# A change to a kernel

A Trainium2 kernel in raw Bass. Each change is traced through the code before it is run; then its result is given, and at the end why.

## The inputs

From the reference program:

~~~python
kernel_name = 'mk_adj_resnorm_d4_adj_r2_917f06'
~~~

The reference program's inputs, by name, type and shape:

~~~text
x: float32 [2048, 64]
adj: float32 [2048, 2048]
L0_gnn_W: float32 [128, 64]
L0_gnn_b: float32 [64]
L1_gnn_t: float32 [1]
L1_gnn_B: float32 [64, 64]
L1_gnn_W1: float32 [65, 128]
L1_gnn_b1: float32 [128]
L1_gnn_W2: float32 [128, 64]
L1_gnn_b2: float32 [64]
L2_gnn_weight: float32 [64, 64]
L2_gnn_bias: float32 [64]
L3_gnn_kernel: float32 [64, 64]
L3_gnn_bias: float32 [64]
~~~

## The kernel

This version passes the check below. Parts that the changes do not touch are left out, as marked.

~~~python
from contextlib import ExitStack
import numpy as np
import concourse.bass as bass
from concourse import mybir
ALU = mybir.AluOpType
ACT = mybir.ActivationFunctionType
AX_X = mybir.AxisListType.X
F32 = mybir.dt.float32
F16 = mybir.dt.float16
BF16 = mybir.dt.bfloat16
I32 = mybir.dt.int32
I16 = mybir.dt.int16
U16 = mybir.dt.uint16
RMAX = bass.bass_isa.ReduceOp.max
P = 128
QD = 32
NQ = P // QD
CW = 512
# ... lines 19 to 30 left out
def gnn_kernel(nc, x, adj, wpack, cpack, out):
    N, D = x.shape
    NB = N // P
    NE = N // CW
    NR = NB // NE
# ... lines 36 to 39 left out
    CR, CTOT = column_ranges(CCOLS)
    PART_SCALE = [None, 4096.0, 4096.0, 16384.0]
    SUM_SCALE = [None, 1 / 4096.0, 2.0 ** (127 - NEIGHBOURS) / 4096.0, 1 / 16384.0]
    with ExitStack() as ctx:
# ... lines 44 to 47 left out
        def sem(name):
            return ctx.enter_context(nc.semaphore(name))
        stage = sb("stage", [P, SLOTS, NQ, QROWS], F32)
        AT = sb("AT", [P, NB, NE, CW], BF16)
        WT = sb("WT", [P, NE, NB, CW], I16)
        XP = sb("XP", [P, 2, NB, 2 * D], F16)
        X = sb("X", [P, NB, D], F32)
        Z = sb("Z", [P, NB, D], F32)
        XB = sb("XB", [P, NB, D], F32)
        weights = sb("weights", [P, WTOT], F32)
        cb = sb("cb", [P, CTOT], BF16)
# ... lines 59 to 66 left out
        root = sb("root", [P, NE, 2, NR], F32)
        power = sb("power", [P, 2, NB], F32)
        wmean = sb("wmean", [P, len(CENTRED)], F32)
        xmean = sb("xmean", [P, NB], F32)
# ... lines 71 to 86 left out
        xs = sb("xs", [P, 8], F32)
        xt0 = diag[:].rearrange("p c n -> p (c n)").bitcast(F32).rearrange("p (k n) -> p k n", k=2)
        sumL, xtL, hid = stage[:, 0], stage[:, 2], stage[:, 3]
        psS = [psum(f"psS{i}", [P, CW], F32) for i in range(2)]
        psC = [psum(f"psC{i}", [P, CW], F32) for i in range(2)]
        psN = [psum(f"psN{i}", [P, CW], F32) for i in range(2)]
        psX = psum("psX", [P, CW], F32)
        psH = psum("psH", [P, CW], F32)
        x_loaded = sem("x_loaded")
        consts_loaded = sem("consts_loaded")
        own_weights_loaded = sem("own_weights_loaded")
        weights_loaded = sem("weights_loaded")
        filled = [sem(f"filled{i}") for i in range(ALL_SLOTS)]
        transposed = sem("transposed")
        h_bias_ready = sem("h_bias_ready")
# ... lines 102 to 107 stand in the diff
        counts_taken = sem("counts_taken")
        deg_ready = sem("deg_ready")
        deg_taken = sem("deg_taken")
# ... lines 111 to 113 left out
        sum_ready = sem("sum_ready")
# ... lines 115 to 119 left out
        z_ready = sem("z_ready")
        z_taken = sem("z_taken")
# ... lines 122 to 128 left out
        root_ready = sem("root_ready")
        x_ready = sem("x_ready")
# ... lines 131 to 135 left out
        n2_ready = sem("n2_ready")
        nroot_ready = sem("nroot_ready")
        atanh_in = sem("atanh_in")
# ... lines 139 to 145 stand in the diff
        def W(name, upto=None):
            return weights[:, WR[name][0]:WR[upto or name][1]]
        def C(name):
            return cb[:, CR[name][0]:CR[name][1]]
        def chunk(e, n=1):
            return slice(NR * e, NR * (e + n))
        def layer_chunk(l, e):
            return NE * l + e
        def parts_count(l, e):
            return 1 if l == 0 else 2 + layer_chunk(l - 1, e)
        def per_node(row):
            return row.unsqueeze(2).to_broadcast([P, row.shape[1], D])
        def per_feature(row, n=NR):
            return row.unsqueeze(1).to_broadcast([P, n, D])
        def natural(cols):
# ... lines 161 to 170 stand in the diff
        def fills_before(m):
            return sum(slot_of(k) == slot_of(m) for k in range(m))
        def slot(s):
            if s < SLOTS:
                return stage[:, s]
            flat = WT[:, s // 2].rearrange("p k n -> p (k n)").bitcast(F32)
            return flat[:, (s % 2) * N:(s % 2 + 1) * N].rearrange("p (Q j) -> p Q j", Q=NQ)
        CHAIN = NB // 2
        def chain_block(bank, k):
            return (NB - 1 if bank == 0 else CHAIN - 1) - k
# ... lines 181 to 186 stand in the diff
            def load_lower(m):
                if m >= ALL_SLOTS:
                    sp.wait_ge(transposed, m - 8 + 1 if m < 12 else m - 6 + 1)
                for q in range(NQ // 2):
                    sp.dma_start(slot(slot_of(m))[QD * q:QD * (q + 1)], ad[m, q]
# ... lines 192 to 220 stand in the diff
                pool.wait_ge(ss_ready, e + 1)
                nc.gpsimd.tensor_tensor(ssroot[:, chunk(e)], ss[:, chunk(e)], power[:, 0, 0:NR],
                                        ALU.pow).then_inc(ssroot_ready, 1)
            def var_root(l, e):
                pool.wait_ge(var_ready, layer_chunk(l, e) + 1)
                n = 2 if l == 2 else 1
                nc.gpsimd.tensor_tensor(root[:, e, 0:n], var[:, e, 0:n], power[:, 0:n, 0:NR],
                                        ALU.pow).then_inc(root_ready, 1)
            def diagonals(e):
                pool.wait_ge(deg_taken, e + 1)
                nc.gpsimd.tensor_tensor(diag[:, chunk(e)], C("paired").unsqueeze(1).to_broadcast([P, NR, P]),
                                        ndeg[:, chunk(e)].unsqueeze(2).to_broadcast([P, NR, P]), ALU.mult
                                        ).then_inc(diag_ready, 1)
            def residual(l, e):
                pool.wait_ge(x_ready, layer_chunk(l - 1, e) + 1)
                if l == 1 and e == 0:
                    pool.wait_ge(centred, 1)
                nc.gpsimd.tensor_tensor(XB[:, chunk(e)], X[:, chunk(e)], per_feature(W(f"b{l}")),
                                        ALU.add).then_inc(xb_ready, 1)
            def norm_root(h):
                pool.wait_ge(n2_ready, h + 1)
                cs = chunk(2 * h, 2)
                nc.gpsimd.tensor_tensor(nroot[:, cs], n2[:, cs], power[:, 1, 0:2 * NR], ALU.pow
                                        ).then_inc(nroot_ready, 1)
            nc.gpsimd.memset(power[:, 0], -0.5)
            nc.gpsimd.memset(v[:, :, D:D + 1], LN_EPS)
            nc.gpsimd.memset(power[:, 1], 0.5).then_inc(power_ready, 1)
# ... lines 248 to 275 stand in the diff
                var_root(3, e)
        @block.scalar
        def _(act):
            def load_upper(m):
                if m >= ALL_SLOTS:
                    act.wait_ge(transposed, m - 8 + 1 if m < 12 else m - 6 + 1)
# ... lines 282 to 287 stand in the diff
                    act.wait_ge(scale_ready, 1)
                if l == 0 and e >= 2:
                    act.wait_ge(z_ready, e - 1)
                to = xt0[:, e % 2] if l == 0 else xtL[:, e]
                scale = xs[:, 3:4] if l == 0 else SUM_SCALE[1]
                nc.scalar.activation(to, psX[:], ACT.Copy, scale=scale).then_inc(xt_taken, 1)
            def take_counts(e):
                act.wait_ge(counts_ready, e + 1)
                if e >= 2:
                    act.wait_ge(chain_ready, NB * (e - 2) + 2)
                nc.scalar.activation(cnt[:, e % 2].rearrange("p r (k h) b -> p (r k) h b", h=2), natural(psH[:]),
                                     ACT.Copy).then_inc(counts_taken, 1)
            def take_sum(l, e):
                i = layer_chunk(l, e)
                act.wait_ge(sum_ready, i + 1)
# ... lines 303 to 305 left out
                scale = xs[:, 3:4] if l == 0 else SUM_SCALE[l]
                nc.scalar.activation(to.rearrange("p (k h b) -> p k h b", h=2, b=QD), natural(sum_bank(l, e)[:]),
                                     ACT.Copy, scale=scale).then_inc(sum_taken, 1)
# ... lines 309 to 313 left out
            def take_hidden(e):
# ... lines 315 to 317 left out
                nc.scalar.activation(hid[:, e], psX[:], ACT.Tanh, bias=W("h_bias")).then_inc(hid_taken, 1)
            def squares(l, e):
                act.wait_ge(dense_taken, layer_chunk(l, e) + 1)
                nc.scalar.activation(v[:, chunk(e), 0:D], t[:, chunk(e)], ACT.Square, scale=0.125
                                     ).then_inc(square_ready, 1)
            def norm_tanh(e):
                act.wait_ge(norm_ready, e + 1)
                nc.scalar.activation(tanh[:, chunk(e)], norm[:, chunk(e)], ACT.Tanh).then_inc(tanh_ready, 1)
            def norm_squares(e):
                act.wait_ge(dense_ready, layer_chunk(3, e) + 1)
                rows = dense_bank(3, e)[:].rearrange("p (r f) -> p r f", r=NR)[:, :, D:2 * D]
                nc.scalar.activation(v[:, chunk(e), 0:D], rows, ACT.Square).then_inc(sq_ready, 1)
            def project(e):
                act.wait_ge(gain_ready, e // 2 + 1)
                rows = dense_bank(3, e)[:].rearrange("p (r f) -> p r f", r=NR)[:, :, 0:D]
                for r in range(NR):
# ... lines 334 to 345 stand in the diff
                nc.scalar.activation(logs[:, 0, cs], norm[:, cs], ACT.Ln, bias=1.0, scale=1.0)
# ... lines 347 to 372 stand in the diff
                    take_xt(1, 1)
                    take_hidden(1)
            for n in range(CHAIN_IN_SUMS[3], CHAIN_LOOP):
                take_chain(n)
            take_sum(1, 0)
            take_xt(1, 2)
            take_sum(1, 1)
# ... lines 380 to 386 stand in the diff
            take_hidden(3)
            take_sum(1, 3)
            squares(1, 2)
            squares(1, 3)
            take_sum(2, 0)
            take_sum(2, 1)
            squares(2, 0)
            take_sum(2, 2)
            squares(2, 1)
# ... lines 396 to 403 stand in the diff
            take_sum(3, 1)
            norm_squares(0)
# ... lines 406 to 413 left out
            take_logs(1)
            squares(3, 0)
# ... lines 416 to 425 stand in the diff
            def step(ins):
                steps[0] += 1
                ins.then_inc(dve_step, 1)
                dve.wait_ge(dve_step, steps[0])
            def transposes(m):
                e, r = m // NR, m % NR
                dve.wait_ge(filled[slot_of(m)], 16 * NQ * (fills_before(m) + 1))
                halves = slot(slot_of(m)).rearrange("p Q j -> p (Q j)").bitcast(BF16).rearrange(
                    "p (k h c a w) -> p k h c a w", k=2, h=2, a=QD, w=2)
                to = AT[:, :, e, P * r:P * (r + 1)].rearrange("p c (k b h) -> p k c b h", k=2, h=2)
                nc.vector.transpose(to[:, :, :, :, 0], halves[:, :, 0, :, :, 1])
                nc.vector.transpose(to[:, :, :, :, 1], halves[:, :, 1, :, :, 1]).then_inc(transposed, 1)
            def split(l, e, rows, scale):
                parts = XP[:, l % 2, chunk(e)]
# ... lines 440 to 449 stand in the diff
                step(nc.vector.tensor_scalar(degp[:, cs], psH[:, cs], 1.0, 1.0, ALU.add, ALU.max))
                step(nc.vector.scalar_tensor_tensor(floor[:, cs], degp[:, cs], 1e-24, degp[:, cs], ALU.mult, ALU.mult))
                nc.vector.tensor_scalar(ndeg[:, cs], psH[:, cs], -1.0, None, ALU.mult).then_inc(deg_taken, 1)
            def activate0(e):
                rows = psN[0][:, 0:NR * D].rearrange("p (r f) -> p r f", r=NR)
                dve.wait_ge(dz_ready, e + 1)
                dve.wait_ge(dense_ready, e + 1)
                nc.vector.tensor_tensor(t[:, chunk(e)], rows, Z[:, chunk(e)], ALU.add).then_inc(dense_taken, 1)
                dve.wait_ge(dense_taken, e + 1)
                step(nc.vector.tensor_scalar(y[:], t[:, chunk(e)], 0.0, None, ALU.max))
                step(nc.vector.tensor_tensor(u[:], y[:], y[:], ALU.mult))
                step(nc.vector.tensor_reduce(ss[:, chunk(e)], u[:], AX_X, ALU.add))
                nc.vector.tensor_tensor(ss[:, chunk(e)], ss[:, chunk(e)], floor[:, chunk(e)], ALU.max
                                        ).then_inc(ss_ready, 1)
                step(nc.vector.tensor_reduce(ymean[:], y[:], AX_X, ALU.add))
                step(nc.vector.scalar_tensor_tensor(y[:], per_node(ymean[:]), -1.0 / D, y[:], ALU.mult, ALU.add))
            def combine0(e):
                te = t[:, chunk(e)]
                dve.wait_ge(ssroot_ready, e + 1)
                step(nc.vector.tensor_tensor(te, y[:], per_node(ssroot[:, chunk(e)]), ALU.mult))
                step(nc.vector.tensor_tensor(te, te, XB[:, chunk(e)], ALU.add))
                step(nc.vector.tensor_tensor(u[:], te, te, ALU.mult))
                step(nc.vector.tensor_reduce(var[:, e, 1], u[:], AX_X, ALU.add))
                nc.vector.tensor_scalar(var[:, e, 0], var[:, e, 1], 1.0 / D, LN_EPS, ALU.mult, ALU.add
                                        ).then_inc(var_ready, 1)
            def variance(l, e):
                i = layer_chunk(l, e)
                dve.wait_ge(square_ready, i - NE + 1)
                if l == 2:
                    step(nc.vector.tensor_reduce(var[:, e, 1], v[:, chunk(e), 0:D], AX_X, ALU.add))
                    nc.vector.tensor_scalar(var[:, e, 0], var[:, e, 1], LN_EPS, None, ALU.add).then_inc(var_ready, 1)
                else:
                    nc.vector.tensor_reduce(var[:, e, 0], v[:, chunk(e)], AX_X, ALU.add).then_inc(var_ready, 1)
            def normalise(l, e):
                i = layer_chunk(l, e)
# ... lines 485 to 492 stand in the diff
                rows = dense_bank(l, e)[:, 0:NR * D].rearrange("p (r f) -> p r f", r=NR)
# ... lines 494 to 500 stand in the diff
                nc.vector.tensor_scalar(norm[:, cs], norm[:, cs], 8.0, 10.0, ALU.mult, ALU.min).then_inc(norm_ready, 1)
                dve.wait_ge(norm_ready, e + 1)
# ... lines 503 to 513 stand in the diff
                dve.wait_ge(sq_ready, 2 * h + 2)
                nc.vector.tensor_reduce(n2[:, cs], v[:, cs, 0:D], AX_X, ALU.add).then_inc(n2_ready, 1)
                dve.wait_ge(n2_ready, h + 1)
                step(nc.vector.tensor_scalar(n2c[:, cs], n2[:, cs], 1.0, None, ALU.min))
                step(nc.vector.tensor_scalar(p, n2c[:, cs], 1.0 / 13, None, ALU.mult))
                for odd in (11, 9, 7, 5, 3):
                    step(nc.vector.scalar_tensor_tensor(p, p, 1.0 / odd, n2c[:, cs], ALU.add, ALU.mult))
                step(nc.vector.tensor_scalar(g, n2c[:, cs], 0.0625, None, ALU.is_ge))
            def log_in(h):
                cs = chunk(2 * h, 2)
                n, p, q = norm[:, cs], series[:, cs], inv[:, cs]
                dve.wait_ge(nroot_ready, h + 1)
                nc.vector.tensor_scalar(n, nroot[:, cs], 0.999, None, ALU.min).then_inc(atanh_in, 1)
# ... lines 527 to 530 left out
            def log_map(h):
                cs = chunk(2 * h, 2)
                p, g, q, w = series[:, cs], large[:, cs], inv[:, cs], gain[:, cs]
                dve.wait_ge(ln_ready, h + 1)
                step(nc.vector.tensor_tensor(w, logs[:, 0, cs], logs[:, 1, cs], ALU.subtract))
                step(nc.vector.scalar_tensor_tensor(w, w, 0.5, p, ALU.mult, ALU.subtract))
                step(nc.vector.tensor_tensor(w, w, g, ALU.mult))
                step(nc.vector.tensor_tensor(w, w, p, ALU.add))
                nc.vector.tensor_tensor(w, w, q, ALU.mult).then_inc(gain_ready, 1)
            def add_projected(e):
# ... lines 541 to 543 left out
                nc.vector.tensor_tensor(t[:, chunk(e)], t[:, chunk(e)], XB[:, chunk(e)], ALU.add
                                        ).then_inc(dense_taken, 1)
            dve.wait_ge(x_loaded, 16 * NQ)
# ... lines 547 to 594 stand in the diff
            normalise(1, 0)
            variance(1, 1)
            add_residual(1, 2)
            normalise(1, 1)
            variance(1, 2)
            add_residual(1, 3)
            normalise(1, 2)
            variance(1, 3)
            normalise(1, 3)
# ... lines 604 to 618 stand in the diff
            norm_in(1)
            log_in(1)
# ... lines 621 to 624 left out
            variance(3, 1)
            add_projected(2)
# ... lines 627 to 634 stand in the diff
                bank = sum_bank(l, e)[:]
                if c % NR == 0:
                    pe.wait_ge(parts_ready, parts_count(l, c // NR))
                if c == 0:
                    if l == 0 and e >= 1:
                        pe.wait_ge(sum_taken, e)
                    if l == 1 and e == 1:
                        pe.wait_ge(z_taken, NE)
                    if l == 1 and e == 2:
                        pe.wait_ge(sum_taken, NE)
                    if l == 1 and e == 3:
                        pe.wait_ge(chain_taken, CHAIN_ALL)
                    if l >= 2:
                        pe.wait_ge(sum_taken, layer_chunk(l - 1, e) + 1)
                if l == 2 and c == 0:
                    pe.wait_ge(chain_taken, NB * (e + 1))
                matrix = WT[:, e, c].bitcast(BF16) if l == 2 else AT[:, c, e]
                last = c == NB - 1 and l >= 2
                ins = nc.tensor.matmul(bank, XP[:, l % 2, c], matrix, start=(c == 0), stop=last)
                if last:
                    ins.then_inc(sum_ready, 1)
            def sums(l, e, groups):
                for g in groups:
                    for c in range(NR * g, NR * (g + 1)):
                        sum_block(l, e, c)
            def add_own(l, e):
                if l == 1:
                    pe.wait_ge(diag_ready, e + 1)
                for r in range(NR):
                    c = NR * e + r
                    ins = nc.tensor.matmul(sum_bank(l, e)[:, P * r:P * (r + 1)], XP[:, l % 2, c],
                                           diag[:, c] if l == 1 else C("paired"), start=False, stop=(r == NR - 1))
                ins.then_inc(sum_ready, 1)
            def transpose_x(l, e):
                j = NE * l + e
                if j >= 1:
                    pe.wait_ge(xt_taken, j)
                if l == 1 and e >= 1:
                    pe.wait_ge(hid_taken, e)
                pe.wait_ge(parts_ready, parts_count(l, e))
                for r in range(NR):
                    ins = nc.tensor.matmul(psX[:, P * r:P * (r + 1)], XP[:, l % 2, NR * e + r], C("ident"),
                                           start=True, stop=True)
                ins.then_inc(xt_ready, 1)
            def own_part(e):
# ... lines 680 to 689 stand in the diff
                if e >= 1:
                    pe.wait_ge(deg_taken, e)
                for k in range(NR):
                    for g in range(NQ):
# ... lines 694 to 699 stand in the diff
                    c = NR * e + r
                    ins = nc.tensor.matmul(psH[:, c:c + 1], cnt[:, e % 2, r].rearrange("p Q b -> p (Q b)"),
                                           C("each"), start=True, stop=True)
                ins.then_inc(deg_ready, 1)
# ... lines 704 to 709 stand in the diff
                    nc.tensor.matmul(acc, C(f"begin{bank}"), cnt[:, e % 2].rearrange("p r (k h) b -> p (r k) b h", h=2),
                                     start=True, stop=False)
                else:
                    nc.tensor.matmul(acc, C("past"), AT[:, c + 1, e], start=False, stop=False,
                                     skip_group_check=True)
                nc.tensor.matmul(acc, C("own"), AT[:, c, e], start=False, stop=True,
                                 skip_group_check=(k > 0)).then_inc(chain_ready, 1)
            def hidden(e):
# ... lines 718 to 720 left out
                nc.tensor.matmul(psX[:], W("W1"), xtL[:, e], start=True, stop=True).then_inc(hid_ready, 1)
            def dense(l, e):
                i = layer_chunk(l, e)
                bank = dense_bank(l, e)
                pe.wait_ge(sum_taken, i + 1)
                if l == 0:
                    pe.wait_ge(dense_taken, e) if e else pe.wait_ge(z_taken, NE)
# ... lines 728 to 746 left out
                for r in range(NR):
                    cols = slice(P * r, P * (r + 1))
                    to = bank[:, D * r:D * (r + 1)]
                    if l == 0:
                        ins = nc.tensor.matmul(to, sum0[:, e % 2, cols], W("WB"), start=True, stop=True)
                    if l == 1:
                        nc.tensor.matmul(to, hid[:, e, cols], W("W2"), start=True, stop=False)
                        ins = nc.tensor.matmul(to, sumL[:, e, cols], W("BT"), start=False, stop=True)
                    if l == 2:
                        ins = nc.tensor.matmul(to, sumL[:, e, cols], W("WL2"), start=True, stop=True)
                    if l == 3:
                        ins = nc.tensor.matmul(bank[:, 2 * D * r:2 * D * (r + 1)], sumL[:, e, cols], W("K", "I"),
                                               start=True, stop=True)
                ins.then_inc(dense_ready, 1)
            every = range(NE)
# ... lines 762 to 792 stand in the diff
            counts(e)
            sums(0, e, range(0, 2))
            degrees(e)
            sums(0, e, range(2, 4))
            add_own(0, e)
            for n in range(CHAIN_IN_SUMS[e], CHAIN_LOOP):
                chain(n)
                k = n - CHAIN_IN_SUMS[e] - 2
# ... lines 801 to 809 stand in the diff
            sums(1, 1, late)
            add_own(1, 1)
            dense(1, 0)
            hidden(2)
            for n in range(CHAIN_LOOP, CHAIN_ALL):
                chain(n)
                k = 2 * (n - CHAIN_LOOP)
                if k < 12:
                    sum_block(1, 2, k)
                    sum_block(1, 2, k + 1)
            dense(1, 1)
            transpose_x(1, 3)
            sums(1, 2, late)
            add_own(1, 2)
# ... lines 824 to 854 left out
def packed_weights(inputs):
# ... lines 856 to 861 left out
    cols = {
# ... lines 863 to 870 left out
def packed_constants():
    j1, j = np.meshgrid(np.arange(P), np.arange(P), indexing="ij")
    same = j1 // QD == j // QD
    step, top = float(P), float(P * NEIGHBOURS)
# ... lines 875 to 878 left out
    paired = j1 == (j // (2 * QD) * 2 + j % 2) * QD + j % (2 * QD) // 2
    count = 1.0 * (np.arange(P)[:, None] // QD == np.arange(QD)[None, :])
    cols = {"ident": np.eye(P), "paired": 1.0 * paired, "own": own, "past": block - own,
# ... lines 882 to 901 left out
~~~

## The check

Each version is built for the chip and then run in the instruction-level simulator with its race detector on. The run must end, and the outputs must be finite and agree with the reference within bounds. A version can fail by a data race, a semaphore race, a deadlock, NaN or inf, wrong values, a read of memory that it has not written, or a refusal by the build. The simulator fills memory that was never written with NaN and refuses most reads of bytes that still belong to an earlier tile.

## Change 1, to the kernel above

~~~diff
--- before.py
+++ after.py
@@ -102,6 +102,9 @@
         xmax_ready = sem("xmax_ready")
         xmax_all = sem("xmax_all")
         scale_ready = sem("scale_ready")
+        inverse_ready = sem("inverse_ready")
+        high_ready = sem("high_ready")
+        z_biased = sem("z_biased")
         pool_step = sem("pool_step")
         parts_ready = sem("parts_ready")
         counts_ready = sem("counts_ready")
@@ -139,7 +142,6 @@
         ln_ready = sem("ln_ready")
         gain_ready = sem("gain_ready")
         projected = sem("projected")
-        x_rescaled = sem("x_rescaled")
         power_ready = sem("power_ready")
         centred = sem("centred")
         stored = sem("stored")
@@ -161,10 +163,12 @@
             return cols.rearrange("p (k b h) -> p k h b", b=QD, h=2)
         def sum_bank(l, e):
             return psS[0] if l == 0 else (psS[1], psN[1], psS[0], psC[0])[e]
+        def z_bank(e):
+            return (psN[0], psN[1], psS[1], psC[0])[e]
         def dense_bank(l, e):
             return psN[0] if l == 0 else (psN[0], psH)[e % 2] if l == 1 else (psN[0], psH, psX, psC[1])[e]
-        CHAIN_IN_SUMS = (0, 11, 27, 42)
-        CHAIN_LOOP = 56
+        CHAIN_IN_SUMS = (0, 6, 23, 40)
+        CHAIN_LOOP = 50
         CHAIN_ALL = NB * NE
         def slot_of(m):
             return m if m < 8 else m - 8 if m < 12 else m - 6 if m < 14 else m - 14
@@ -181,6 +185,9 @@
         xd = x.rearrange("(q c b) f -> q b c f", q=NQ, b=QD)
         ad = adj.rearrange("(Q c b) (q j) -> c q b Q j", Q=NQ, c=NB, q=NQ)
         od = out.rearrange("(q c b) f -> q b c f", q=NQ, b=QD)
+        def store(queue, h, q):
+            cs = chunk(2 * h, 2)
+            queue.dma_start(od[q][:, cs], X[QD * q:QD * (q + 1), cs]).then_inc(stored, 16)
         block = ctx.enter_context(nc.Block())
         @block.sync
         def _(sp):
@@ -192,29 +199,31 @@
                                  ).then_inc(filled[slot_of(m)], 16)
             for q in range(NQ // 2):
                 sp.dma_start(X[QD * q:QD * (q + 1)], xd[q]).then_inc(x_loaded, 16)
-            sp.dma_start(cb[:].bitcast(U16), cpack).then_inc(consts_loaded, 16)
             first = WR["WB"][0]
             load_lower(0)
+            sp.dma_start(cb[:].bitcast(U16), cpack).then_inc(consts_loaded, 16)
             sp.dma_start(weights[:, 0:first], wpack[:, 0:first]).then_inc(own_weights_loaded, 16)
             for m in range(1, NR):
                 load_lower(m)
             sp.dma_start(weights[:, first:WTOT], wpack[:, first:WTOT]).then_inc(weights_loaded, 16)
             for m in range(NR, NB):
                 load_lower(m)
-            for e in range(NE):
-                if e < 2:
-                    sp.wait_ge(x_rescaled, e + 1)
-                else:
-                    sp.wait_ge(x_ready, layer_chunk(3, e - 2) + 1)
-                for q in range(NQ):
-                    sp.dma_start(od[q][:, chunk(e)], X[QD * q:QD * (q + 1), chunk(e)]).then_inc(stored, 16)
-            sp.wait_ge(stored, 16 * NE * NQ)
+            sp.wait_ge(x_ready, layer_chunk(3, 1) + 1)
+            for q in range(NQ):
+                store(sp, 0, q)
+            sp.wait_ge(x_ready, layer_chunk(3, 3) + 1)
+            for q in range(NQ // 2):
+                store(sp, 1, q)
+            sp.wait_ge(stored, 16 * 2 * NQ)
         @block.gpsimd
         def _(pool):
+            def add_bias(e):
+                pool.wait_ge(z_taken, e + 1)
+                nc.gpsimd.tensor_tensor(Z[:, chunk(e)], Z[:, chunk(e)], per_feature(W("b0")), ALU.add
+                                        ).then_inc(z_biased, 1)
             def weigh(e):
                 pool.wait_ge(deg_taken, e + 1)
-                if e == 0:
-                    pool.wait_ge(z_taken, NE)
+                pool.wait_ge(z_biased, e + 1)
                 nc.gpsimd.tensor_tensor(Z[:, chunk(e)], Z[:, chunk(e)], per_node(degp[:, chunk(e)]),
                                         ALU.mult).then_inc(dz_ready, 1)
             def l2_root(e):
@@ -248,28 +257,35 @@
             pool.wait_ge(power_ready, 1)
             pool.wait_ge(xmax_ready, 1)
             nc.gpsimd.partition_all_reduce(xs[:, 1:2], xs[:, 0:1], P, RMAX).then_inc(xmax_all, 1)
+            pool.wait_ge(own_weights_loaded, 16)
+            for e in range(NE):
+                add_bias(e)
             pool.wait_ge(consts_loaded, 16)
-            for e in range(NE - 1):
+            for e in range(NE - 2):
                 weigh(e)
-                if e >= 1:
-                    residual(1, e - 1)
                 l2_root(e)
                 var_root(0, e)
                 diagonals(e)
-            weigh(NE - 1)
-            residual(1, NE - 2)
-            l2_root(NE - 1)
-            diagonals(NE - 1)
-            var_root(0, NE - 1)
-            residual(1, NE - 1)
+            e = NE - 2
+            weigh(e)
+            l2_root(e)
+            weigh(e + 1)
+            residual(1, 0)
+            var_root(0, e)
+            diagonals(e)
+            residual(1, 1)
+            l2_root(e + 1)
+            diagonals(e + 1)
+            residual(1, 2)
+            var_root(0, e + 1)
+            residual(1, 3)
             for e in range(NE):
                 var_root(1, e)
                 residual(2, e)
-            var_root(2, 0)
-            for e in range(1, NE):
+            for e in range(NE):
                 var_root(2, e)
-                residual(3, e - 1)
-            residual(3, NE - 1)
+            for e in range(NE):
+                residual(3, e)
             for h in range(2):
                 norm_root(h)
             for e in range(NE):
@@ -282,6 +298,13 @@
                 for q in range(NQ // 2, NQ):
                     act.dma_start(slot(slot_of(m))[QD * q:QD * (q + 1)], ad[m, q]
                                   ).then_inc(filled[slot_of(m)], 16)
+            def split_high():
+                act.wait_ge(inverse_ready, 1)
+                nc.scalar.activation(XP[:, 0, :, 0:D], X[:], ACT.Copy, scale=xs[:, 4:5]).then_inc(high_ready, 1)
+            def take_z(e):
+                act.wait_ge(z_ready, e + 1)
+                nc.scalar.activation(Z[:, chunk(e)], z_bank(e)[:, 0:NR * D].rearrange("p (r f) -> p r f", r=NR),
+                                     ACT.Copy).then_inc(z_taken, 1)
             def take_xt(l, e):
                 act.wait_ge(xt_ready, NE * l + e + 1)
                 if l == 0 and e == 0:
@@ -334,12 +357,6 @@
                     c = NR * e + r
                     ins = nc.scalar.activation(t[:, c], rows[:, r], ACT.Copy, scale=gain[:, c:c + 1])
                 ins.then_inc(projected, 1)
-            def rescale(e):
-                act.wait_ge(root_ready, layer_chunk(3, e) + 1)
-                for r in range(NR):
-                    c = NR * e + r
-                    ins = nc.scalar.activation(X[:, c], t[:, c], ACT.Copy, scale=root[:, e, 0, r:r + 1])
-                ins.then_inc(x_rescaled, 1)
             def take_logs(h):
                 act.wait_ge(atanh_in, h + 1)
                 cs = chunk(2 * h, 2)
@@ -347,26 +364,41 @@
                 nc.scalar.activation(logs[:, 1, cs], norm[:, cs], ACT.Ln, bias=1.0, scale=-1.0).then_inc(ln_ready, 1)
             for q in range(NQ // 2, NQ):
                 act.dma_start(X[QD * q:QD * (q + 1)], xd[q]).then_inc(x_loaded, 16)
-            for m in range(NR):
+            for m in range(NR + 1):
                 load_upper(m)
-            for e in range(NE):
-                take_xt(0, e)
-                load_upper(NR + e)
+            split_high()
+            take_xt(0, 0)
+            load_upper(5)
+            take_xt(0, 1)
+            load_upper(6)
+            take_z(0)
+            take_xt(0, 2)
+            load_upper(7)
+            take_z(1)
+            take_xt(0, 3)
+            load_upper(8)
+            take_z(2)
+            load_upper(9)
+            take_z(3)
+            load_upper(10)
+            load_upper(11)
             for e in range(NE):
                 take_counts(e)
                 if e >= 1 and e < 3:
                     for n in range(CHAIN_IN_SUMS[e], NB * e):
                         take_chain(n)
+                        if n == CHAIN_IN_SUMS[1] + 5:
+                            load_upper(14)
                 take_sum(0, e)
                 if e < 3:
                     for n in range(NB * e, CHAIN_IN_SUMS[e + 1]):
                         take_chain(n)
-                        if e == 0 and n < 4:
-                            load_upper(8 + n)
-                        if e == 1 and n < NB + 2:
-                            load_upper(n - NB + 12)
-                        if e == 1 and n >= NB + 4 and n < NB + 6:
-                            load_upper(n - NB + 10)
+                        if n == 1:
+                            load_upper(12)
+                        if n == CHAIN_IN_SUMS[1] - 1:
+                            load_upper(13)
+                        if n == NB + 1:
+                            load_upper(15)
                 if e == 2:
                     take_xt(1, 0)
                     take_hidden(0)
@@ -380,7 +412,8 @@
             take_hidden(2)
             for n in range(CHAIN_LOOP, CHAIN_ALL):
                 take_chain(n)
-            squares(1, 0)
+                if n == CHAIN_LOOP + 1:
+                    squares(1, 0)
             take_xt(1, 3)
             take_sum(1, 2)
             squares(1, 1)
@@ -396,8 +429,8 @@
             take_sum(2, 3)
             norm_tanh(0)
             squares(2, 2)
+            squares(2, 3)
             norm_tanh(1)
-            squares(2, 3)
             norm_tanh(2)
             norm_tanh(3)
             take_sum(3, 0)
@@ -416,10 +449,11 @@
             squares(3, 1)
             project(2)
             project(3)
-            rescale(0)
-            rescale(1)
             squares(3, 2)
             squares(3, 3)
+            act.wait_ge(x_ready, layer_chunk(3, 3) + 1)
+            for q in range(NQ // 2, NQ):
+                store(act, 1, q)
         @block.vector
         def _(dve):
             steps = [0]
@@ -440,10 +474,6 @@
                 step(nc.vector.tensor_scalar(parts[:, :, 0:D], rows, scale, None, ALU.mult))
                 nc.vector.scalar_tensor_tensor(parts[:, :, D:2 * D], rows, scale, parts[:, :, 0:D],
                                                ALU.mult, ALU.subtract).then_inc(parts_ready, 1)
-            def take_z(e):
-                dve.wait_ge(z_ready, e + 1)
-                rows = psN[e % 2][:, 0:NR * D].rearrange("p (r f) -> p r f", r=NR)
-                nc.vector.tensor_tensor(Z[:, chunk(e)], rows, per_feature(W("b0")), ALU.add).then_inc(z_taken, 1)
             def take_degrees(e):
                 cs = chunk(e)
                 dve.wait_ge(deg_ready, e + 1)
@@ -485,8 +515,8 @@
                 dve.wait_ge(root_ready, i + 1)
                 nc.vector.tensor_tensor(X[:, chunk(e)], t[:, chunk(e)], per_node(root[:, e, 0]), ALU.mult
                                         ).then_inc(x_ready, 1)
-                dve.wait_ge(x_ready, i + 1 if l < 3 else i - 1)
                 if l < 2:
+                    dve.wait_ge(x_ready, i + 1)
                     split(l + 1, e, X[:, chunk(e)], PART_SCALE[l + 1])
             def add_residual(l, e):
                 i = layer_chunk(l, e)
@@ -494,7 +524,7 @@
                 dve.wait_ge(xb_ready, i - NE + 1)
                 dve.wait_ge(dense_ready, i + 1)
                 nc.vector.tensor_tensor(t[:, chunk(e)], rows, XB[:, chunk(e)], ALU.add).then_inc(dense_taken, 1)
-            def exp_map(e):
+            def exp_gain(e):
                 cs = chunk(e)
                 dve.wait_ge(root_ready, layer_chunk(2, e) + 1)
                 step(nc.vector.tensor_tensor(norm[:, cs], root[:, e, 0], root[:, e, 1], ALU.mult))
@@ -503,11 +533,12 @@
                 step(nc.vector.tensor_scalar(gain[:, cs], norm[:, cs], 1e-8, None, ALU.add))
                 step(nc.vector.reciprocal(gain[:, cs], gain[:, cs]))
                 step(nc.vector.tensor_tensor(gain[:, cs], gain[:, cs], root[:, e, 0], ALU.mult))
+            def exp_map(e):
+                cs = chunk(e)
                 dve.wait_ge(tanh_ready, e + 1)
                 step(nc.vector.tensor_tensor(gain[:, cs], gain[:, cs], tanh[:, cs], ALU.mult))
                 step(nc.vector.tensor_tensor(u[:], t[:, cs], per_node(gain[:, cs]), ALU.mult))
                 split(3, e, u[:], PART_SCALE[3])
-                normalise(2, e)
             def norm_in(h):
                 cs = chunk(2 * h, 2)
                 p, g = series[:, cs], large[:, cs]
@@ -547,48 +578,53 @@
             nc.vector.tensor_reduce(xs[:, 0:1], X[:].rearrange("p c f -> p (c f)"), AX_X, ALU.max,
                                     apply_absolute_value=True).then_inc(xmax_ready, 1)
             step(nc.vector.tensor_reduce(xmean[:], X[:], AX_X, ALU.add))
+            transposes(0)
             dve.wait_ge(xmax_all, 1)
             step(nc.vector.tensor_scalar(xs[:, 2:3].bitcast(I32), xs[:, 1:2].bitcast(I32), 0x7F800000, None,
                                          ALU.bitwise_and))
             step(nc.vector.tensor_scalar(xs[:, 2:3], xs[:, 2:3], 2.0 ** -100, 2.0 ** 100, ALU.max, ALU.min))
             nc.vector.tensor_scalar(xs[:, 3:4], xs[:, 2:3], 2.0 ** -14, None, ALU.mult).then_inc(scale_ready, 1)
             dve.wait_ge(scale_ready, 1)
-            step(nc.vector.reciprocal(xs[:, 4:5], xs[:, 3:4]))
-            step(nc.vector.tensor_scalar(XP[:, 0, :, 0:D], X[:], xs[:, 4:5], None, ALU.mult))
+            nc.vector.reciprocal(xs[:, 4:5], xs[:, 3:4]).then_inc(inverse_ready, 1)
+            nc.vector.scalar_tensor_tensor(XB[:], per_node(xmean[:]), -1.0 / D, X[:], ALU.mult, ALU.add)
+            dve.wait_ge(high_ready, 1)
+            dve.wait_ge(inverse_ready, 1)
             nc.vector.scalar_tensor_tensor(XP[:, 0, :, D:2 * D], X[:], xs[:, 4:5], XP[:, 0, :, 0:D],
                                            ALU.mult, ALU.subtract).then_inc(parts_ready, 1)
-            transposes(0)
-            nc.vector.scalar_tensor_tensor(XB[:], per_node(xmean[:]), -1.0 / D, X[:], ALU.mult, ALU.add)
-            transposes(1)
-            dve.wait_ge(own_weights_loaded, 16)
-            take_z(0)
-            transposes(2)
-            take_z(1)
-            take_z(2)
-            transposes(3)
-            take_z(3)
+            for m in range(1, 7):
+                transposes(m)
             dve.wait_ge(weights_loaded, 16)
             nc.vector.scalar_tensor_tensor(W("h_bias"), W("w1t"), W("t"), W("h_bias"), ALU.mult, ALU.add
                                            ).then_inc(h_bias_ready, 1)
+            take_degrees(0)
+            transposes(7)
+            activate0(0)
+            transposes(8)
+            combine0(0)
+            transposes(9)
+            normalise(0, 0)
+            take_degrees(1)
+            transposes(10)
+            transposes(11)
+            activate0(1)
+            transposes(12)
+            combine0(1)
+            transposes(13)
+            normalise(0, 1)
+            take_degrees(2)
+            transposes(14)
+            transposes(15)
+            activate0(2)
             bundle = W(CENTRED[0], CENTRED[-1]).rearrange("p (k f) -> p k f", f=D)
             step(nc.vector.tensor_reduce(wmean[:], bundle, AX_X, ALU.add))
             nc.vector.scalar_tensor_tensor(bundle, wmean[:].unsqueeze(2).to_broadcast([P, len(CENTRED), D]), -1.0 / D,
                                            bundle, ALU.mult, ALU.add).then_inc(centred, 1)
-            for e in range(NE - 1):
-                transposes(NR * e + 4)
-                if e >= 1:
-                    normalise(0, e - 1)
-                take_degrees(e)
-                transposes(NR * e + 5)
-                transposes(NR * e + 6)
-                activate0(e)
-                transposes(NR * e + 7)
-                combine0(e)
-            normalise(0, NE - 2)
-            take_degrees(NE - 1)
-            activate0(NE - 1)
-            combine0(NE - 1)
-            normalise(0, NE - 1)
+            take_degrees(3)
+            combine0(2)
+            activate0(3)
+            normalise(0, 2)
+            combine0(3)
+            normalise(0, 3)
             add_residual(1, 0)
             variance(1, 0)
             add_residual(1, 1)
@@ -604,15 +640,21 @@
             add_residual(2, 0)
             variance(2, 0)
             add_residual(2, 1)
+            exp_gain(0)
             variance(2, 1)
             exp_map(0)
             add_residual(2, 2)
+            add_residual(2, 3)
+            exp_gain(1)
             variance(2, 2)
             exp_map(1)
-            add_residual(2, 3)
             variance(2, 3)
+            exp_gain(2)
             exp_map(2)
+            exp_gain(3)
             exp_map(3)
+            for e in range(NE):
+                normalise(2, e)
             norm_in(0)
             log_in(0)
             log_map(0)
@@ -627,8 +669,8 @@
             add_projected(3)
             variance(3, 2)
             variance(3, 3)
-            normalise(3, 2)
-            normalise(3, 3)
+            for e in range(NE):
+                normalise(3, e)
         @block.tensor
         def _(pe):
             def sum_block(l, e, c):
@@ -680,10 +722,8 @@
                 pe.wait_ge(xt_taken, e + 1)
                 if e == 0:
                     pe.wait_ge(own_weights_loaded, 16)
-                if e >= 2:
-                    pe.wait_ge(z_taken, e - 1)
                 for r in range(NR):
-                    ins = nc.tensor.matmul(psN[e % 2][:, D * r:D * (r + 1)], xt0[:, e % 2, P * r:P * (r + 1)], W("WA"),
+                    ins = nc.tensor.matmul(z_bank(e)[:, D * r:D * (r + 1)], xt0[:, e % 2, P * r:P * (r + 1)], W("WA"),
                                            start=True, stop=True)
                 ins.then_inc(z_ready, 1)
             def counts(e):
@@ -694,6 +734,24 @@
                         ins = nc.tensor.matmul(psH[QD * g:QD * (g + 1)], C("count"), AT[:, NQ * g + k, e],
                                                start=(k == 0), stop=(k == NR - 1))
                 ins.then_inc(counts_ready, 1)
+            def first_half(h):
+                cols = slice(2 * P * h, 2 * P * (h + 1))
+                pe.wait_ge(transposed, 2 * h + 2)
+                for k in range(NR):
+                    for g in range(NQ):
+                        ins = nc.tensor.matmul(psH[QD * g:QD * (g + 1), cols], C("count"), AT[:, NQ * g + k, 0, cols],
+                                               start=(k == 0), stop=(k == NR - 1))
+                if h == 1:
+                    ins.then_inc(counts_ready, 1)
+                for c in range(NB):
+                    nc.tensor.matmul(psS[0][:, cols], XP[:, 0, c], AT[:, c, 0, cols], start=(c == 0), stop=False)
+                    if h == 1 and c == NB // 2 - 1:
+                        degrees(0)
+                for r in range(2 * h, 2 * h + 2):
+                    ins = nc.tensor.matmul(psS[0][:, P * r:P * (r + 1)], XP[:, 0, r], C("paired"), start=False,
+                                           stop=(r % 2 == 1))
+                if h == 1:
+                    ins.then_inc(sum_ready, 1)
             def degrees(e):
                 pe.wait_ge(counts_taken, e + 1)
                 for r in range(NR):
@@ -704,6 +762,8 @@
             def chain(n):
                 e, k, bank = n // NB, n % NB // 2, n % 2
                 acc, c = psC[bank][:], chain_block(bank, k)
+                if n == 0:
+                    pe.wait_ge(z_taken, NE)
                 if n >= 2:
                     pe.wait_ge(chain_taken, n - 1)
                 if k == 0:
@@ -762,31 +822,37 @@
             late = range(NE - 1, NE)
             pe.wait_ge(consts_loaded, 16)
             transpose_x(0, 0)
-            for e in every:
-                if e + 1 < NE:
-                    transpose_x(0, e + 1)
-                own_part(e)
+            transpose_x(0, 1)
+            own_part(0)
+            transpose_x(0, 2)
+            own_part(1)
+            first_half(0)
+            transpose_x(0, 3)
+            own_part(2)
+            own_part(3)
+            first_half(1)
             for e in range(NE - 1):
-                pe.wait_ge(transposed, NR * (e + 1))
-                counts(e)
-                for c in range(NB):
-                    sum_block(0, e, c)
-                    if c == NB // 2 - 1:
-                        degrees(e)
-                    n = CHAIN_IN_SUMS[e] + c // 2
-                    if c % 2 == 1 and n < NB * e:
-                        chain(n)
-                add_own(0, e)
+                if e >= 1:
+                    pe.wait_ge(transposed, NR * (e + 1))
+                    counts(e)
+                    for c in range(NB):
+                        sum_block(0, e, c)
+                        if c == NB // 2 - 1:
+                            degrees(e)
+                        n = CHAIN_IN_SUMS[e] + c // 2
+                        if c % 2 == 1 and n < NB * e:
+                            chain(n)
+                    add_own(0, e)
                 for n in range(NB * e, CHAIN_IN_SUMS[e + 1]):
                     chain(n)
                     if n % NB == 1:
                         dense(0, e)
+                    if e == 2 and NB * e + 2 <= n < NB * e + 6:
+                        sum_block(1, 0, n - NB * e - 2)
+                        sum_block(1, 1, n - NB * e - 2)
             transpose_x(1, 0)
-            sums(1, 0, range(0, 1))
             hidden(0)
-            sums(1, 1, range(0, 1))
             transpose_x(1, 1)
-            sums(1, 0, range(1, 2))
             hidden(1)
             e = NE - 1
             pe.wait_ge(transposed, NB)
@@ -801,9 +867,8 @@
                 if k == -1:
                     dense(0, e)
                 if 0 <= k < 8:
+                    sum_block(1, 0, NR + k)
                     sum_block(1, 1, NR + k)
-                if 8 <= k < 12:
-                    sum_block(1, 0, k)
             sums(1, 0, late)
             add_own(1, 0)
             transpose_x(1, 2)
~~~

### Trace

1. The diff, in order:
   - Semaphores `inverse_ready`, `high_ready` and `z_biased` are added, and `x_rescaled` is dropped.
   - `z_bank` spreads the own part over psN[0], psN[1], psS[1] and psC[0].
   - `CHAIN_IN_SUMS` goes from (0, 11, 27, 42) to (0, 6, 23, 40), and `CHAIN_LOOP` from 56 to 50.
   - `store` is added; SP stores h=0 and two quarters of h=1, ACT the other two.
   - Pool gets `add_bias`, and its order of roots and residuals changes.
   - ACT gets `split_high` and `take_z`, a new load schedule and a new chain loop, and loses `rescale`.
   - DVE loses `take_z`; `exp_map` is divided and the order rewritten.
   - PE gets `first_half` for e=0, `chain(0)` waits on `z_taken`, and the main loop is rewritten.

2. Sizes. `sum_bank` and `z_bank` have four entries per e, `transposes` reaches m=15 and `pe.wait_ge(transposed, NB)` closes the last chunk. So NE=4, NB=16, NR=4. There are 16 chain steps per e and CHAIN_ALL is 64.

3. Is XP's high part ordered across engines? DVE does `reciprocal(...).then_inc(inverse_ready, 1)`; ACT waits for 1 and writes `XP[:, 0, :, 0:D]` with `high_ready`; DVE waits for both before it forms the low part and raises `parts_ready`, on which PE waits. X was waited for by DVE through `x_loaded` before the reciprocal. A [P,1] scale pointer is legal on ScalarE by the Trainium skill's ScalarE page. Each read has a wait in front of it.

4. Z and its bias. ACT writes Z without bias and raises `z_taken`; Pool waits for `z_taken` e+1, adds b0 after `own_weights_loaded`, and raises `z_biased`; `weigh` waits for `z_biased` e+1. The Pool-to-Pool read therefore has a semaphore. The order is closed by `pool.wait_ge(z_biased, e + 1)`.

5. Z banks. Does anything overwrite psS[1] or psC[0] before ACT has read them? `chain(0)` waits for `z_taken` 4 before writing psC[0]. `sum_block(1, 0, 0)`, the first other writer of psS[1], is issued on PE after chain(0). `dense(0, 0)` rewrites psN[0] after `z_taken` NE. xt0 slot e%2 is refilled by `take_xt(0, e)` only after `act.wait_ge(z_ready, e - 1)`, for example 1 at e=2. Closed.

6. `first_half`. h=0 waits for `transposed` 2 and uses columns 0:256; h=1 waits for 4 and uses 256:512. Would the second `start=True` in psS[0] damage the first half? It clears bits over the bank, not data, and the first half's last matmul precedes it, so the sums stay. The Trainium skill's PSUM page states both. `counts_ready` and `sum_ready` rise once, at h=1; `degrees(0)` waits for `counts_taken` 1, and ACT reaches `take_counts(0)` after loads 8 to 11, which need `transposed` of at most 4. DVE issues transposes 1 to 6 before `take_degrees(0)`. No cycle here.

7. Slot loads. m=12 needs `transposed` 7, reached by transposes(6). m=13 needs 8, reached by transposes(7) after `take_degrees(0)`. On ACT load 12 comes after n=1 and load 13 after n=5. Neither is needed by DVE before it is issued.

8. The chain schedule on PE. For e=0 the loop `for n in range(NB * e, CHAIN_IN_SUMS[e + 1])` runs n=0..5, with `dense(0, 0)` after n=1. For e=1, inside the sum loop, `n = CHAIN_IN_SUMS[e] + c // 2` with `if c % 2 == 1 and n < NB * e`:
   - c=1: n=6
   - c=7: n=9
   - c=15: n=13

   There are eight odd values of c, so chains 6..13 are issued. Then `add_own(0, 1)`, then `range(16, 23)` starts at n=16.

9. Are chains 14 and 15 issued anywhere else on PE? The later loops start at 32 (e=2, up to 39), at 40 (to 49) and at 50 (to 63), and in e=2 the sum loop gives 23..30. So 14, 15 and 31 have no issue. The old numbers gave 11..18 cut to 11..15, and 27..34 cut to 27..31, which covered every step; the new first entries leave gaps of two and one.

10. The consumer. ACT at e=1 runs `for n in range(CHAIN_IN_SUMS[e], NB * e): take_chain(n)`, that is n=6..15. PE at `chain(16)` executes `pe.wait_ge(chain_taken, n - 1)`, value 15. `chain_ready` is raised once per issued chain, so after 0..13 it stands at 14. The body of `take_chain` is left out; a take of chain 14 that waits for its own result needs `chain_ready` 15. Fourteen takes give `chain_taken` 14. PE waits for 15, and the fifteenth chain result that ACT needs would be produced only by PE beyond that wait.

11. Can anything else raise the counts? `chain_ready` is raised only at the end of `chain`, in PE's stream. PE stops at chain(16), before `dense(0, 1)`, which follows chain(17). DVE then waits in `activate0(1)` for `dense_ready` 2. ACT in `take_chain(14)` has not reached `take_sum(0, 1)`. The wait closes into a loop that no other engine breaks.

12. The rest, briefly. `exp_map` divided into gain and map keeps its `tanh_ready` wait. Stores wait for `x_ready` 14 and 16 on SP, and 16 on ACT, and `stored` totals 16·8=128, matching `16 * 2 * NQ`. The deferred `normalise(2, e)` loop leaves t unread by others until `project`, which DVE gates through `gain_ready`.

13. Weighing. The bias, bank and split accesses close on printed waits; the riskiest of them, psC[0] as a Z bank, closes on `z_taken` NE in `chain(0)`. The missing chains 14 and 15 hold on every schedule and stop PE at chain(16) early in the run, before any output is stored. The only unseen piece is the exact wait inside `take_chain`. The forecast is a hang.

Verdict before the run: it deadlocks (chance of passing: 4 in 100).

### Result

The version deadlocked.

~~~text
DeadlockException: Deadlock detected!
simulate(): machine quiescent with 28 timeline(s) still parked — deadlock:
  core 0 I-1231: parked on SemWait { wait: SyncWait { sync_type: semaphore, id: 128, ant_name: Some("chain_taken"), wait_mode: sem_ge_imm, wait_value: Some(15), wait_reg: None }, receive_overhead_ns: 29 }
  core 0 I-137: parked on SemWait { wait: SyncWait { sync_type: semaphore, id: 140, ant_name: Some("ss_ready"), wait_mode: sem_ge_imm, wait_value: Some(2), wait_reg: None }, receive_overhead_ns: 35 }
  core 0 I-310: parked on SemWait { wait: SyncWait { sync_type: semaphore, id: 127, ant_name: Some("chain_ready"), wait_mode: sem_ge_imm, wait_value: Some(15), wait_reg: None }, receive_overhead_ns: 8 }
[cut]
~~~

## Trying a fix

Step 10 found it: PE's `chain(16)` is parked on `chain_taken` 15, and the wait for `chain_ready` 15 likely sits in `take_chain(14)`. `ss_ready` 2 is Pool's `l2_root(1)`, starved downstream. The first entries 6 and 23 must become 8 and 24, which also restores chain 31.

~~~diff
--- before.py
+++ after.py
@@ -168,5 +168,5 @@
         def dense_bank(l, e):
             return psN[0] if l == 0 else (psN[0], psH)[e % 2] if l == 1 else (psN[0], psH, psX, psC[1])[e]
-        CHAIN_IN_SUMS = (0, 6, 23, 40)
+        CHAIN_IN_SUMS = (0, 8, 24, 40)
         CHAIN_LOOP = 50
         CHAIN_ALL = NB * NE
~~~

PE then issues 0..7, 8..15, 16..23, 24..31, 32..39, 40..49 and 50..63: every chain once, in the order in which ACT takes them. Load 13 moves behind take 7 and load 14 behind take 13; they need `transposed` 8 and 9, which DVE reaches without them. Chains 6 and 7 need only chunk 0. A second fault in the reordered tail, or a wait in a left-out line, remains possible, but none shows in the printed lines. Chance of passing: 85 in 100.

The patched version passed the check.

The run confirms that 8 and 24 end the deadlock; the patched version was not run on a chip. The patch cures the fault: PE now issues the missing chains, 31 included. It gives up the entries 6 and 23, so chains 6 and 7 now run before the e=1 sums, and chain 23 before the e=2 sums, instead of between them; the rest of the change stays. The try guessed at the left-out body of `take_chain`, and marked that as likely.

## Why change 1 failed

Rule, from the code: every chain index from 0 to 63 must be issued once by PE, because ACT takes them in order and `chain(n)` waits for ACT's takes. The sum loops of e=1 and e=2 have eight slots each, so the second and third entries may leave at most eight steps of their chunk; the old 11 and 27 left five each.

A chip would hang too: the waits cannot be met on any schedule, and the Trainium skill's page on debugging hangs lists unsatisfiable semaphore waits as a cause. That is not run.

The trace in hindsight. The forecast of the trace was right. Steps 8 to 10 decided it.

One side remark is loosely put. Step 12 says the loop "leaves t unread by others until `project`", but `project` writes t rather than reading it, so what the `gain_ready` wait orders is an overwrite. The outcome does not depend on it.

Step 10 rested on the left-out body of `take_chain`; the parked wait for `chain_ready` 15 settles that doubt. Step 9's missing chain 31 was not reached in the failing run, and the patched version issues it.

To carry over. When a change moves the start indices of work interleaved into a loop of fixed length, count the slots and check that the ranges on the issuing engine cover every index once, and that those on the consuming engine do too.
